# A change to a kernel

A Trainium2 kernel in raw Bass. Each change is traced through the code before it is run; then its result is given, and at the end why.

## The inputs

The reference program's inputs, by name, type and shape:

~~~text
x: float32 [100000, 64]
src: int32 [50000]
dst: int32 [50000]
L0_gnn_W1a: float32 [128, 64]
L0_gnn_b1a: float32 [64]
L0_gnn_W1b: float32 [64, 64]
L0_gnn_b1b: float32 [64]
L0_gnn_gamma1: float32 [64]
L0_gnn_beta1: float32 [64]
L0_gnn_W2a: float32 [128, 64]
L0_gnn_b2a: float32 [64]
L0_gnn_W2b: float32 [64, 64]
L0_gnn_b2b: float32 [64]
L0_gnn_gamma2: float32 [64]
L0_gnn_beta2: float32 [64]
L1_gnn_W1: float32 [64, 128]
L1_gnn_b1: float32 [128]
L1_gnn_W2: float32 [128, 64]
L1_gnn_b2: float32 [64]
~~~

## The kernel

This version passes the check below. Parts that the changes do not touch are left out, as marked.

~~~python
import concourse.bass as bass
import concourse.mybir as mybir
from concourse.alu_op_type import AluOpType as ALU
from contextlib import ExitStack
F32, BF16, I32 = mybir.dt.float32, mybir.dt.bfloat16, mybir.dt.int32
ACT = mybir.ActivationFunctionType
AX = mybir.AxisListType.X
P = 128
N, E, C, HID = 100000, 50000, 64, 128
K = 4
GE = K * P
TILES = -(-E // P)
NG = -(-TILES // (2 * K)) * 2
CH = 4
R = 8
GN = R * P
ND = -(-N // (2 * GN)) * 2
NP = ND * GN
LASTP = (N - (ND - 1) * GN) // R
CB = C + 1
PAD = float(2 ** 20)
EPS = 1e-5
ZA, ZA_FIRST, ZB = 28, 6, NG // 2
ZC = NP * C // P // ZA
assert (ND - 1) * GN < N and LASTP * R == N - (ND - 1) * GN and NG == ND
assert NP * C // P % ZA == 0 and NP // P % ZB == 0 and NP * CB // P // ZB <= ZC
assert CH * P >= NG * K and PAD > N
UNITS = (ND - 2) // 2
LAG = 4
RAW_LOADS = 3 * 3 + 5
EC1, EC2, GCN1, GCN2 = range(4)
def build(nc, x, src, dst, W1a, b1a, W1b, b1b, gamma1, beta1, W2a, b2a, W2b, b2b, gamma2, beta2,
          gW1, gb1, gW2, gb2, out):
    def dram(name, shape):
        return nc.dram_tensor(name, shape, F32, kind="Internal").ap()
    tabA = dram("tabA", (NP, C))
    tabB = dram("tabB", (NP, CB))
    m1e = dram("m1e", (NG * C, GE))
    x1 = dram("x1", (NP, C))
    hs = dram("hs", (NP, C))
    gt = dram("gt", (NP, C))
    def nodes(t, c=C):
        return t.rearrange("(g p r) c -> g p (r c)", p=P, r=R)
    m1e_g = m1e.rearrange("(g c) e -> g c e", c=C)
    tabA_g, tabB_g, x1_g, hs_g, gt_g = (nodes(t) for t in (tabA, tabB, x1, hs, gt))
    FULL = (ND - 1) * GN
    x_g, out_g = nodes(x[0:FULL, :]), nodes(out[0:FULL, :])
    x_last = x[FULL:N, :].rearrange("(p r) c -> p (r c)", r=R)
    out_last = out[FULL:N, :].rearrange("(p r) c -> p (r c)", r=R)
    with ExitStack() as ctx:
        def sb(name, shape, dt=F32):
            return ctx.enter_context(nc.sbuf_tensor(name, shape, dt))
        def sem(name):
            return ctx.enter_context(nc.semaphore(name))
        def two(name, shape, dt=F32):
            return [sb(f"{name}{s}", shape, dt) for s in range(2)]
        zeros = sb("zeros", [P, ZC])
        ident = sb("ident", [P, P])
        ident16 = sb("ident16", [P, P], BF16)
        ones = sb("ones", [P, GE])
        eps = sb("eps", [P, 1])
        raw = sb("raw", [P, 4, CH, P], I32)
        rows = sb("rows", [P, 10, CH, P])
        gidx = sb("gidx", [P, NG, 2 * K], I32)
        sidx = sb("sidx", [P, NG, 2 * K], I32)
        flags = sb("flags", [P, NG, 2 * K], BF16)
        masks = sb("masks", [P, NG, 2 * K])
        Wc = [sb(f"Wc{l}", [P, C]) for l in range(2)]
        Wtmp = sb("Wtmp", [P, 2, C])
        Weff = sb("Weff", [P, C])
        Wb = [sb(f"Wb{l}", [C, C]) for l in range(2)]
        cols = sb("cols", [P, 12])
        B1A, B1B, GA1, BE1, B2A, B2B, GA2, BE2, GB1 = range(9)
        gw1 = sb("gw1", [P, HID])
        gw2 = sb("gw2", [HID, C])
        gb2r = sb("gb2r", [P, C])
        acc = sb("acc", [1, 2, C])
        bn = sb("bn", [P, 8])
        a1, c1, bias2 = sb("a1", [P, 1]), sb("c1", [P, 1]), sb("bias2", [C, 1])
        diag = sb("diag", [C, 2, C])
        bnrow = sb("bnrow", [P, 2, C])
        gi, si = two("gi", [P, 2 * K], I32), two("si", [P, K], I32)
        fl, mk = two("fl", [P, K], BF16), two("mk", [P, K])
        G = two("G", [P, K, 2 * C])
        MF = two("MF", [P, GE])
        xc, sq = two("xc", [P, 2 * K, C]), two("sq", [P, 2 * K, C])
        H = two("H", [P, K, 2 * C])
        XC = [t[:, :, :] for t in xc] + [t[:, :, :].rearrange("p k (a c) -> p (k a) c", a=2) for t in H]
        ln = two("ln", [P, 5, R])
        TS = two("TS", [P, GE])
        A1 = sb("A1", [C, GE])
        A2 = two("A2", [C, GE])
        M = two("M", [CB, GE])
        MT = two("MT", [P, K, 2, CB])
        dis = sb("dis", [P, ND, R])
        deg = two("deg", [P, R])
        DA, DC = two("DA", [P, R, C]), two("DC", [P, R, C])
        X0 = DA + [sb(f"X{s}", [P, R, C]) for s in (2, 3)]
        DB = [sb(f"DB{s}", [P, R, CB]) for s in range(4)]
        U, V = two("U", [P, R, C]), two("V", [P, R, C])
        Z, O = two("Z", [P, R, C]), two("O", [P, R, C])
        X1 = Z + [sb(f"X1{s}", [P, R, C]) for s in (2, 3)]
        HS = O + [sb(f"HS{s}", [P, R, C]) for s in (2, 3)]
        ZT = two("ZT", [P, GE])
        HT = sb("HT", [P, 2, GE])
        iota_i = sb("iota_i", [P, 4, NG], I32)
        steps = sb("steps", [P, 4, NG])
        below = sb("below", [P, NG])
        missing = sb("missing", [P, 2])
        ready = sb("ready", [P, NG])
        units = sb("units", [1, 2, NG + 1])
        plan = sb("plan", [1, NG + 1], I32)
        bank = [ctx.enter_context(nc.psum_tensor(f"bank{b}", [P, GE], F32)) for b in range(8)]
        pT, pU1, pU2, pB, pS = bank[0], bank[3], bank[4], bank[5], [bank[6], bank[7]]
        pF = [bank[1], bank[2]]
        pBk = pB[:, 0:K * CB].rearrange("p (k c) -> p k c", c=CB)
        pFg, pZT, pH, pG = bank[1], [bank[2], bank[3]], [bank[4], bank[6]], bank[7]
        s_held = sem("held")
        s_const, s_ident, s_zero = sem("const_built"), sem("ident_ready"), sem("zero_ready")
        s_raw, s_wts, s_pad = sem("raw_loaded"), sem("weights_loaded"), sem("pad_written")
        s_zA, s_zB = sem("tabA_cleared"), sem("tabB_cleared")
        s_rows, s_rowsT, s_idx = (sem(n) for n in (
            "rows_ready", "rows_turned", "indices_ready"))
        s_iota, s_last, s_ready, s_avail, s_plan = (sem(n) for n in (
            "iota_ready", "last_dst_spread", "ready_marked", "ready_counted", "plan_ready"))
        s_wcat, s_set = sem("weights_stacked"), sem("setup_step")
        s_gi, s_si = [sem(f"gather_idx{s}") for s in range(2)], [sem(f"scatter_idx{s}") for s in range(2)]
        s_g, s_sc = [sem(f"gathered{s}") for s in range(2)], [sem(f"scattered{s}") for s in range(2)]
        s_ml, s_ms = [sem(f"m1e_loaded{s}") for s in range(2)], [sem(f"m1e_stored{s}") for s in range(2)]
        s_fl, s_mk, s_flT = sem("flags_staged"), sem("masks_staged"), sem("flags_spread")
        s_sum, s_mean, s_xc, s_sq, s_ssq, s_std, s_rstd, s_h = (sem(n) for n in (
            "ln_sum", "ln_mean", "ln_centred", "ln_squared", "ln_sumsq", "ln_std", "ln_rstd", "ln_out"))
        s_T, s_TS, s_back = sem("turned"), sem("turned_copied"), sem("dst_spread")
        s_u1, s_a1, s_u2, s_a2 = sem("layer1_sum"), sem("layer1_out"), sem("layer2_sum"), sem("layer2_out")
        s_scan, s_cnt, s_mT, s_mt, s_mq = (sem(n) for n in (
            "scanned", "counted", "result_turned", "result_copied", "result_squared"))
        s_st, s_acc = sem("stats_sum"), sem("stats_added")
        s_bnc = sem("bn_columns")
        s_bn, s_bnsd, s_bnp, s_fold = sem("bn_step"), sem("bn_std"), sem("bn_product"), sem("bn_folded")
        s_ld = [[sem(f"dense_loaded{ph}{s}") for s in range(2 if ph else 4)] for ph in range(3)]
        s_wr = [[sem(f"dense_stored{ph}{s}") for s in range(2 if ph else 4)] for ph in range(3)]
        s_x1w = [sem(f"x1_stored{s}") for s in range(4)]
        s_v, s_x1, s_used, s_o = sem("dense_shifted"), sem("stream_ready"), sem("dense_used"), sem("dense_out")
        s_deg, s_dis, s_dsq, s_drs = sem("degree_root"), sem("dis_ready"), sem("dense_squared"), sem("dense_rstd")
        s_z0, s_z, s_zT, s_zTS = sem("agg_added"), sem("agg_scaled"), sem("agg_turned"), sem("agg_copied")
        s_hm, s_hr, s_gm = sem("hidden_sum"), sem("hidden_out"), sem("gcn_product")
        s_credit = 2
        s_f0, s_f1, s_f2 = sem("final_added"), sem("final_scaled"), sem("final_biased")
        def need(eng, s, value):
            if not (isinstance(value, int) and value <= 0):
                eng.wait_ge(s, value)
        def held(eng):
            eng.sem_inc(s_held, 1)
        def run(eng, step, last=None):
            for h in range(2):
                step(h, 0)
                step(h, 1)
            if last is None:
                with eng.Fori(2, NG // 2) as h:
                    step(h, 0)
                    step(h, 1)
            else:
                with eng.Fori(2, NG // 2 - 1) as h:
                    step(h, 0)
                    step(h, 1)
                step(NG // 2 - 1, 0)
                last(NG // 2 - 1, 1)
        def run_dense(eng, step):
            for h in range(2):
                for s in range(2):
                    step(h, s, 2 * h + s, 1)
            with eng.Fori(1, NG // 4) as q:
                for j in range(4):
                    step(2 * q + j // 2, j % 2, j, q + 1)
            for s in range(2):
                step(NG // 2 - 1, s, s, NG // 4 + 1)
        def done(ph, h, s):
            return NG * ph + 2 * h + s + 1
        def gath(ph, h):
            before = 0 if ph == EC1 else 16 * K * (NG // 2) * (ph + 1)
            return before + 16 * K * (2 if ph == EC1 else 1) * (h + 1)
        def scat(ph, h):
            return 16 * K * ((NG // 2) * ph + h + 1)
        def at(t, h, s):
            return t[bass.ds(2 * h + s, 1), :, :].rearrange("a p f -> p (a f)")
        def flat(t):
            return t[:, :, :].rearrange("p r c -> p (r c)")
        def node_io(h, s, last, tile, whole, part):
            if last:
                return flat(tile)[0:LASTP, :], part
            return flat(tile), at(whole, h, s)
        def group(ph, h, s):
            return 2 * h + s if ph == EC1 else (NG - 1 - s) - 2 * h
        def node_group(v, j):
            if isinstance(v, int) and v == UNITS:
                return 0 if j else ND - 1
            return (ND - 2 - j) - 2 * v
        def rows_of(t, g):
            return t[bass.ds(g, 1), :, :].rearrange("a p f -> p (a f)")
        def plan_at(eng, h):
            if isinstance(h, int) and 2 * h + 1 < LAG:
                return None
            before = eng.value_load(plan[0:1, bass.ds(2 * h + 1, 1)], min_val=0, max_val=UNITS - 1)
            after = eng.value_load(plan[0:1, bass.ds(2 * h + 2, 1)], min_val=0, max_val=UNITS)
            return before, after
        def planned(eng, plan_of_pair, *parts):
            if plan_of_pair is not None:
                before, after = plan_of_pair
                with eng.If(after > before):
                    for part in parts:
                        part(before)
        def run_pairs(eng, pair):
            pair(0)
            pair(1)
            with eng.Fori(2, NG // 2 - 1) as h:
                pair(h)
            pair(NG // 2 - 1)
        def remaining(eng, unit):
            first = eng.value_load(plan[0:1, NG:NG + 1], min_val=0, max_val=UNITS)
            with eng.If(first < UNITS):
                with eng.Fori(first, UNITS) as v:
                    unit(v)
            unit(UNITS)
        block = ctx.enter_context(nc.Block())
        @block.sync
        def _(sp):
            sp.wait_ge(s_pad, 1)
            W = P * (CH - 1)
            T6 = E // P - W
            rest = E - (E // P) * P
            def load_rows(a, v, shift):
                last = rest - max(shift, 0)
                if shift >= 0:
                    full = v[shift:shift + W * P].rearrange("(c t e) -> t c e", t=P, e=P)
                    sp.dma_start(raw[:, a, 0:CH - 1, :], full).then_inc(s_raw, 16)
                else:
                    sp.dma_start(raw[0:1, a, 0, 1:P], v[0:P - 1].rearrange("(t e) -> t e", t=1)).then_inc(s_raw, 16)
                    sp.dma_start(raw[1:P, a, 0, :], v[P - 1:P - 1 + (P - 1) * P].rearrange("(t e) -> t e", e=P)).then_inc(s_raw, 16)
                    sp.dma_start(raw[:, a, 1:CH - 1, :], v[P * P - 1:W * P - 1].rearrange("(c t e) -> t c e", t=P, e=P)).then_inc(s_raw, 16)
                b = W * P + shift
                sp.dma_start(raw[0:T6, a, CH - 1, :], v[b:b + T6 * P].rearrange("(t e) -> t e", e=P)).then_inc(s_raw, 16)
                b += T6 * P
                sp.dma_start(raw[T6:T6 + 1, a, CH - 1, 0:last], v[b:b + last].rearrange("(t e) -> t e", t=1)).then_inc(s_raw, 16)
            load_rows(0, src, 0)
            load_rows(1, dst, 0)
            load_rows(2, dst, 1)
            load_rows(3, dst, -1)
            sp.wait_ge(s_idx, 8)
            def stage(ph, h, s, back):
                need(sp, s_g[s], gath(ph, h - 1) if not (isinstance(h, int) and h == 0 and ph == EC1) else 0)
                held(sp)
                n = 2 * K if ph == EC1 else K
                sp.dma_start(gi[s][:, 0:n], gidx[:, bass.ds(group(ph, h, s), 1), 0:n].rearrange("p a n -> p (a n)")).then_inc(s_gi[s], 16)
            def stage_scatter(ph, h, s):
                need(sp, s_sc[s], scat(ph, h - 1))
                held(sp)
                o = 0 if ph == EC1 else K
                sp.dma_start(si[s][:, :], sidx[:, bass.ds(group(ph, h, s), 1), o:o + K].rearrange("p a n -> p (a n)")).then_inc(s_si[s], 16)
            def edge_loads(ph, unit=None):
                def step(h, s):
                    stage(ph, h, s, 0)
                    if ph == EC1 and s == 1:
                        sp.dma_start(vB[bass.ds(h, 1), :, :].rearrange("a p f -> p (a f)"), zeros[:, 0:NP * CB // P // ZB]).then_inc(s_zB, 16)
                    if ph == EC2:
                        need(sp, s_back, done(ph, h, s) - 2 - NG)
                        sp.dma_start(MF[s][C:P, :], m1e_g[bass.ds(group(ph, h, s), 1), :, :].rearrange("a c e -> c (a e)")).then_inc(s_ml[s], 16)
                    if not (isinstance(h, int) and h == 0):
                        tail(ph, h - 1, s)
                    if ph == EC1 and isinstance(h, int) and (h, s) == (0, 1):
                        load_weights()
                    if unit and s == 1:
                        planned(sp, plan_at(sp, h), unit)
                def tail(ph, h, s):
                    stage_scatter(ph, h, s)
                    if ph == EC1:
                        sp.wait_ge(s_scan, done(ph, h, s))
                        sp.dma_start(m1e_g[bass.ds(group(ph, h, s), 1), :, :].rearrange("a c e -> c (a e)"), M[s][0:C, :]).then_inc(s_ms[s], 16)
                run(sp, step)
                tail(ph, NG // 2 - 1, 0)
                tail(ph, NG // 2 - 1, 1)
            def load_weights():
                for l, (wa, wb) in enumerate(((W1a, W1b), (W2a, W2b))):
                    sp.dma_start(Wc[l][0:C, :], wa[C:2 * C, :]).then_inc(s_wts, 16)
                    sp.dma_start(Wc[l][C:P, :], wa[0:C, :]).then_inc(s_wts, 16)
                    sp.dma_start(Wtmp[C:P, l, :], wa[C:2 * C, :]).then_inc(s_wts, 16)
                    sp.dma_start(Wb[l][:, :], wb[:, :]).then_inc(s_wts, 16)
                for j, v in ((B1A, b1a), (B1B, b1b), (GA1, gamma1), (BE1, beta1), (B2A, b2a), (B2B, b2b),
                             (GA2, gamma2), (BE2, beta2), (GB1, gb1)):
                    sp.dma_start(cols[0:v.shape[0], j:j + 1], v.rearrange("(p a) -> p a", a=1)).then_inc(s_wts, 16)
                sp.dma_start(gw1[0:C, :], gW1[:, :]).then_inc(s_wts, 16)
                sp.dma_start(gw1[C:P, :], gW1[:, :]).then_inc(s_wts, 16)
                sp.dma_start(gw2[:, :], gW2[:, :]).then_inc(s_wts, 16)
                sp.dma_start(gb2r[:, :], gb2.rearrange("(a c) -> a c", a=1).to_broadcast([P, C])).then_inc(s_wts, 16)
            sp.wait_ge(s_zero, 1)
            vB = tabB.rearrange("(z p r) c -> z p (r c)", z=ZB, p=P)
            edge_loads(EC1)
            for s in range(2):
                sp.wait_ge(s_ms[s], 16 * (NG // 2))
            edge_loads(EC2)
            for s in range(2):
                sp.wait_ge(s_sc[s], scat(EC2, NG // 2 - 1))
            def stream_loads(h, s, slot, rounds):
                first = isinstance(h, int) and h < 2
                if not first:
                    sp.wait_ge(s_v, 2 * (2 * h + s - 3))
                    sp.wait_ge(s_deg, 2 * h + s - 3)
                last = isinstance(h, int) and h == NG // 2 - 1 and s == 1
                tile, rows = node_io(h, s, last, X0[slot], x_g, x_last)
                sp.dma_start(tile, rows).then_inc(s_ld[0][slot], 16)
                sp.dma_start(flat(DB[slot]), at(tabB_g, h, s)).then_inc(s_ld[0][slot], 16)
                if not first:
                    stores(h - 2, s, slot)
            def stores(h, s, slot):
                sp.wait_ge(s_x1, 2 * h + s + 1)
                sp.dma_start(at(x1_g, h, s), flat(X1[slot])).then_inc(s_x1w[slot], 16)
                sp.wait_ge(s_o, 2 * h + s + 1)
                sp.dma_start(at(hs_g, h, s), flat(HS[slot])).then_inc(s_wr[0][slot], 16)
            run_dense(sp, stream_loads)
            for s in range(2):
                stores(NG // 2 - 2, s, 2 + s)
            for s in range(2):
                stores(NG // 2 - 1, s, s)
            def gcn_loads(v):
                for j in range(2):
                    sp.wait_ge(s_used, 2 * v + j - 1 + s_credit)
                    held(sp)
                    for t, d in ((DA, hs_g), (DC, tabA_g)):
                        sp.dma_start(flat(t[j]), rows_of(d, node_group(v, j))).then_inc(s_ld[1][j], 16)
            def final_loads(v):
                for j in range(2):
                    sp.wait_ge(s_o, 2 * ND + 2 * v + j - 1)
                    held(sp)
                    for t, d in ((DA, gt_g), (DC, tabA_g), (V, x1_g)):
                        sp.dma_start(flat(t[j]), rows_of(d, node_group(v, j))).then_inc(s_ld[2][j], 16)
            sp.wait_ge(s_plan, 1)
            edge_loads(GCN1, gcn_loads)
            for s in range(2):
                sp.wait_ge(s_sc[s], scat(GCN1, NG // 2 - 1))
            remaining(sp, gcn_loads)
            for s in range(4):
                sp.wait_ge(s_x1w[s], 16 * len(range(s, NG, 4)))
            for s in range(2):
                sp.wait_ge(s_wr[1][s], 16 * (UNITS + 2))
            edge_loads(GCN2, final_loads)
            for s in range(2):
                sp.wait_ge(s_sc[s], scat(GCN2, NG // 2 - 1))
            remaining(sp, final_loads)
            for s in range(2):
                sp.wait_ge(s_wr[2][s], 16 * (UNITS + 2))
        @block.gpsimd
        def _(pool):
            pool.iota(iota_i[:, 0, :], pattern=[[1, NG]], base=0, channel_multiplier=0).then_inc(s_iota, 1)
            pool.iota(iota_i[:, 1, :].rearrange("p (h s) -> p h s", s=2), pattern=[[1, NG // 2], [1, 2]], base=-1, channel_multiplier=0).then_inc(s_iota, 1)
            pool.iota(iota_i[:, 2, :], pattern=[[0, NG]], base=(ND - 3) * GN, channel_multiplier=-2 * GN).then_inc(s_iota, 1)
            pool.iota(iota_i[:, 3, :].rearrange("p (h s) -> p h s", s=2), pattern=[[0, NG // 2], [1, 2]], base=0, channel_multiplier=0).then_inc(s_iota, 1)
            pool.memset(ident[:, :], 0.0).then_inc(s_const, 1)
            pool.wait_ge(s_const, 1)
            pool.affine_select(out=ident[:, :], in_=ident[:, :], compare_op=ALU.not_equal, fill=1.0,
                               base=0, pattern=[[-1, P]], channel_multiplier=1).then_inc(s_ident, 1)
            def edges(ph):
                table = {EC1: x, EC2: tabA, GCN1: hs, GCN2: gt}[ph]
                target = tabB if ph == EC2 else tabA
                width = CB if ph == EC2 else C
                def gather(h, s):
                    pool.wait_ge(s_gi[s], 16 * ((NG // 2) * ph + h + 1))
                    need(pool, s_xc if ph == EC1 else s_T, done(ph, h, s) - 2)
                    held(pool)
                    for k in range(K):
                        for side in range(2 if ph == EC1 else 1):
                            pool.indirect_dma_start(
                                out=G[s][:, k, side * C:(side + 1) * C], out_offset=None, in_=table[:, :],
                                in_offset=bass.IndirectOffsetOnAxis(ap=gi[s][:, side * K + k:side * K + k + 1], axis=0),
                            ).then_inc(s_g[s], 16)
                def scatter(h, s):
                    pool.wait_ge(s_si[s], 16 * ((NG // 2) * ph + h + 1))
                    pool.wait_ge(s_mt, done(ph, h, s))
                    held(pool)
                    for k in range(K):
                        pool.indirect_dma_start(
                            out=target[:, :], out_offset=bass.IndirectOffsetOnAxis(ap=si[s][:, k:k + 1], axis=0),
                            in_=MT[s][:, k, 0, 0:width], in_offset=None, bounds_check=N - 1, oob_is_err=False,
                        ).then_inc(s_sc[s], 16)
                def step(h, s):
                    gather(h, s)
                    if not (isinstance(h, int) and h == 0):
                        scatter(h - 1, s)
                if ph == EC1:
                    for h, s in ((0, 0), (0, 1), (1, 0), (1, 1), (2, 0)):
                        gather(h, s)
                    pool.wait_ge(s_zA, 16 * ZA)
                    for s in range(2):
                        scatter(0, s)
                    scatter(1, 0)
                    gather(2, 1)
                    scatter(1, 1)
                    with pool.Fori(3, NG // 2) as h:
                        step(h, 0)
                        step(h, 1)
                else:
                    run(pool, step)
                scatter(NG // 2 - 1, 0)
                scatter(NG // 2 - 1, 1)
                for s in range(2):
                    pool.wait_ge(s_sc[s], scat(ph, NG // 2 - 1))
            edges(EC1)
            pool.wait_ge(s_zB, 16 * ZB)
            edges(EC2)
            pool.wait_ge(s_fold, 2)
            def shift(h, s, slot, rounds):
                pool.wait_ge(s_ld[0][slot], 32 * rounds)
                need(pool, s_x1, done(0, h, s) - 2)
                pool.tensor_tensor(U[s][:, :, :], DB[slot][:, :, 0:C], bnrow[:, 0:1, :].to_broadcast([P, R, C]), ALU.mult).then_inc(s_v, 1)
                pool.tensor_tensor(V[s][:, :, :], X0[slot][:, :, :], bnrow[:, 1:2, :].to_broadcast([P, R, C]), ALU.add).then_inc(s_v, 1)
            run_dense(pool, shift)
            for s in range(4):
                pool.wait_ge(s_wr[0][s], 16 * len(range(s, NG, 4)))
            edges(GCN1)
            for s in range(2):
                pool.wait_ge(s_wr[1][s], 16 * (UNITS + 2))
            edges(GCN2)
        @block.scalar
        def _(act):
            def edges(ph, first_half=(), second_half=(), after_pair=()):
                conv = ph in (EC1, EC2)
                width = CB if ph == EC2 else C
                def front(h, s):
                    n = done(ph, h, s)
                    if ph == EC1:
                        act.wait_ge(s_xc, n)
                        need(act, s_ssq, n - 2)
                        act.activation(sq[s][:, :, :], xc[s][:, :, :], ACT.Square).then_inc(s_sq, 1)
                        act.wait_ge(s_ssq, n)
                        act.activation(ln[s][:, 3, :], ln[s][:, 2, :], ACT.Sqrt, bias=eps[:, :], scale=1.0 / C).then_inc(s_std, 1)
                    act.wait_ge(s_T, n)
                    if conv:
                        need(act, s_u1, n - 2)
                    else:
                        need(act, s_scan, n - 2)
                    p = P if ph == EC1 else C
                    act.activation(TS[s][0:p, :], pT[0:p, :], ACT.Copy).then_inc(s_TS, 1)
                def result(h, s):
                    n = done(ph, h, s)
                    act.wait_ge(s_mT, n)
                    need(act, s_sc[s], scat(ph, h - 1))
                    if conv:
                        need(act, s_st, n - 2)
                    act.activation(MT[s][:, :, 0, 0:width], pBk[:, :, 0:width], ACT.Copy).then_inc(s_mt, 1)
                    if conv:
                        act.activation(MT[s][:, :, 1, 0:C], pBk[:, :, 0:C], ACT.Square).then_inc(s_mq, 1)
                def layer1(h, s):
                    n = done(ph, h, s)
                    act.wait_ge(s_u1, n)
                    need(act, s_u2, n - 1)
                    act.activation(A1[:, :], pU1[0:C, :], ACT.Relu,
                                   bias=cols[0:C, B1A:B1A + 1] if ph == EC1 else bias2[:, :]).then_inc(s_a1, 1)
                def layer2(h, s):
                    n = done(ph, h, s)
                    act.wait_ge(s_u2, n)
                    need(act, s_scan, n - 2)
                    b = B1B if ph == EC1 else B2B
                    act.activation(A2[s][:, :], pU2[0:C, :], ACT.Relu, bias=cols[0:C, b:b + 1]).then_inc(s_a2, 1)
                def step(h, s):
                    first = isinstance(h, int) and h == 0 and s == 0
                    prev = (h, 0) if s == 1 else (h - 1, 1)
                    front(h, s)
                    if conv and not first:
                        layer2(*prev)
                    if conv:
                        layer1(h, s)
                    if not first:
                        result(*prev)
                def gcn_pair(h):
                    step(h, 0)
                    this = plan_at(act, h) if first_half else None
                    planned(act, this, *first_half)
                    previous = None if isinstance(h, int) and h == 0 else plan_at(act, h - 1)
                    planned(act, previous, *after_pair)
                    step(h, 1)
                    planned(act, this, *second_half)
                if conv:
                    run(act, step)
                    layer2(NG // 2 - 1, 1)
                else:
                    run_pairs(act, gcn_pair)
                result(NG // 2 - 1, 1)
                if not conv:
                    planned(act, plan_at(act, NG // 2 - 1), *after_pair)
            act.wait_ge(s_zero, 1)
            act.wait_ge(s_raw, 16 * RAW_LOADS)
            wA = NP * C // P // ZA
            vA = tabA.rearrange("(z p r) c -> z p (r c)", z=ZA, p=P)
            for z in range(ZA):
                if z == ZA_FIRST:
                    for s in range(2):
                        act.wait_ge(s_gi[s], 16)
                act.dma_start(vA[z], zeros[:, 0:wA]).then_inc(s_zA, 16)
            act.wait_ge(s_wts, 16 * 21)
            def deviation(steps):
                act.wait_ge(s_bn, steps)
                act.activation(bn[0:C, 4:5], bn[0:C, 3:4], ACT.Sqrt, bias=eps[0:C, :]).then_inc(s_bnsd, 1)
            edges(EC1)
            deviation(4)
            act.wait_ge(s_fold, 1)
            edges(EC2)
            deviation(8 + 5 + 2 + 4)
            def prev_of(h, s):
                return (h, 0) if s == 1 else (h - 1, 1)
            def prev_slot(slot, rounds):
                return (slot - 1, rounds) if slot else (3, rounds - 1)
            def deviation_rows(h, s):
                act.wait_ge(s_ssq, NG + 2 * h + s + 1)
                act.activation(ln[s][:, 3, :], ln[s][:, 2, :], ACT.Sqrt, bias=eps[:, :], scale=1.0 / C).then_inc(s_std, 1)
            def normal_rows(h, s, slot, rounds):
                act.wait_ge(s_drs, 2 * h + s + 1)
                if not (isinstance(h, int) and h < 2):
                    act.wait_ge(s_wr[0][slot], 16 * (rounds - 1))
                for r in range(R):
                    last = act.activation(HS[slot][:, r, :], XC[slot][:, r, :], ACT.Relu, scale=ln[s][:, 4, r:r + 1])
                last.then_inc(s_o, 1)
            def stream(h, s, slot, rounds):
                n = 2 * h + s + 1
                first = isinstance(h, int) and h == 0 and s == 0
                act.wait_ge(s_ld[0][slot], 32 * rounds)
                need(act, s_dis, n - 2)
                act.activation(deg[s][:, :], DB[slot][:, :, C:CB].rearrange("p r c -> p (r c)"), ACT.Sqrt, bias=ones[:, 0:1]).then_inc(s_deg, 1)
                if not first:
                    deviation_rows(*prev_of(h, s))
                act.wait_ge(s_xc, NG + n)
                act.activation(sq[s][:, :, :], XC[slot], ACT.Square).then_inc(s_dsq, 1)
                if not first:
                    normal_rows(*prev_of(h, s), *prev_slot(slot, rounds))
            run_dense(act, stream)
            deviation_rows(NG // 2 - 1, 1)
            normal_rows(NG // 2 - 1, 1, 1, NG // 4 + 1)
            count = lambda v, j: 2 * v + j + 1 + s_credit
            def copy_turned(v):
                for j in range(2):
                    act.wait_ge(s_zT, count(v, j))
                    act.wait_ge(s_hm, 2 * (count(v, j) - 2))
                    act.activation(ZT[j][:, :], pZT[j][:, :], ACT.Copy).then_inc(s_zTS, 1)
            def hidden(j):
                def part(v):
                    act.wait_ge(s_gm, count(v, j) - 1)
                    for half in range(2):
                        act.wait_ge(s_hm, 2 * count(v, j) - 1 + half)
                        act.activation(HT[:, half, :], pH[half][:, :], ACT.Relu, bias=cols[:, GB1:GB1 + 1]).then_inc(s_hr, 1)
                return part
            def store_gt(j):
                def part(v):
                    act.wait_ge(s_o, ND + 2 * v + j + 1)
                    act.dma_start(rows_of(gt_g, node_group(v, j)), flat(O[j])).then_inc(s_wr[1][j], 16)
                return part
            def gcn_unit(v):
                for part in (copy_turned, hidden(0), hidden(1), store_gt(0), store_gt(1)):
                    part(v)
            def store_output(v):
                for j in range(2):
                    act.wait_ge(s_o, 2 * ND + 2 * v + j + 1)
                    if isinstance(v, int) and j == 0:
                        act.dma_start(out_last, flat(O[j])[0:LASTP, :]).then_inc(s_wr[2][j], 16)
                    else:
                        act.dma_start(rows_of(out_g, node_group(v, j)), flat(O[j])).then_inc(s_wr[2][j], 16)
            act.sem_inc(s_zTS, s_credit)
            act.sem_inc(s_hr, 2 * s_credit)
            for s in range(2):
                act.sem_inc(s_wr[1][s], 16)
                act.sem_inc(s_wr[2][s], 16)
            act.wait_ge(s_plan, 1)
            edges(GCN1, (copy_turned, hidden(0)), (hidden(1), store_gt(0)), (store_gt(1),))
            remaining(act, gcn_unit)
            edges(GCN2, after_pair=(store_output,))
            remaining(act, store_output)
        @block.vector
        def _(dve):
            dve.memset(raw[:, 0, :, :], 0)
            dve.memset(raw[:, 1:4, :, :], int(PAD)).then_inc(s_pad, 1)
            dve.memset(zeros[:, :], 0.0).then_inc(s_zero, 1)
            done_set = [0]
            def chain(ins):
                done_set[0] += 1
                ins.then_inc(s_set, 1)
                dve.wait_ge(s_set, done_set[0])
            chain(dve.memset(ones[:, :], 1.0))
            chain(dve.memset(eps[:, :], EPS))
            chain(dve.memset(acc[:, :, :], 0.0))
            dve.wait_ge(s_ident, 1)
            chain(dve.tensor_copy(ident16[:, :], ident[:, :]))
            dve.wait_ge(s_raw, 16 * RAW_LOADS)
            SRC, DST, SE, SS, EQP, EQN, ME, MS, CUR, TMP = range(10)
            dve.tensor_copy(rows[:, SRC, :, :], raw[:, 0, :, :])
            chain(dve.tensor_copy(rows[:, CUR, :, :], raw[:, 1, :, :]))
            chain(dve.tensor_copy(rows[:, TMP, :, :], raw[:, 3, :, :]))
            chain(dve.tensor_tensor(rows[:, EQP, :, :], rows[:, CUR, :, :], rows[:, TMP, :, :], ALU.is_equal))
            chain(dve.tensor_copy(rows[:, TMP, :, :], raw[:, 2, :, :]))
            chain(dve.tensor_tensor(rows[:, EQN, :, :], rows[:, CUR, :, :], rows[:, TMP, :, :], ALU.is_equal))
            dve.tensor_scalar(rows[:, DST, :, :], rows[:, CUR, :, :], float(N - 1), None, ALU.min)
            dve.scalar_tensor_tensor(rows[:, SS, :, :], rows[:, EQP, :, :], PAD, rows[:, CUR, :, :], ALU.mult, ALU.add)
            chain(dve.scalar_tensor_tensor(rows[:, SE, :, :], rows[:, EQN, :, :], PAD, rows[:, CUR, :, :], ALU.mult, ALU.add))
            dve.tensor_scalar(rows[:, ME, :, :], rows[:, SE, :, :], float(N), None, ALU.is_lt)
            dve.tensor_scalar(rows[:, MS, :, :], rows[:, SS, :, :], float(N), None, ALU.is_lt).then_inc(s_rows, 1)
            dve.wait_ge(s_rowsT, 1)
            turned = ((gidx, 0, SRC), (gidx, K, DST), (sidx, 0, SE), (sidx, K, SS),
                      (flags, 0, EQP), (flags, K, EQN), (masks, 0, ME), (masks, K, MS))
            for t, o, a in turned:
                dve.tensor_copy(t[:, :, o:o + K], bank[a][:, 0:NG * K].rearrange("p (g k) -> p g k", k=K)).then_inc(s_idx, 1)
            dve.wait_ge(s_idx, len(turned))
            dve.wait_ge(s_iota, 4)
            chain(dve.tensor_copy(steps[:, :, :], iota_i[:, :, :]))
            dve.wait_ge(s_last, 1)
            chain(dve.tensor_scalar(below[:, :], bank[0][:, K - 1:NG * K:K], steps[:, 2, 0:1], None, ALU.is_lt))
            chain(dve.tensor_reduce(missing[:, 0:1], below[:, :], AX, ALU.add))
            chain(dve.tensor_scalar(missing[:, 1:2], missing[:, 0:1], -1.0, float(NG - 1 + LAG), ALU.mult, ALU.add))
            dve.tensor_scalar(ready[:, :], steps[:, 0, :], missing[:, 1:2], None, ALU.is_ge).then_inc(s_ready, 1)
            dve.wait_ge(s_avail, 1)
            chain(dve.tensor_tensor(units[:, 0, 0:NG], bank[1][0:1, 0:NG], steps[0:1, 1, :], ALU.min))
            chain(dve.tensor_scalar(units[:, 0, 0:NG], units[:, 0, 0:NG], 0.0, None, ALU.max))
            chain(dve.memset(units[:, 1, 0:1], 0.0))
            chain(dve.tensor_tensor_scan(units[:, 1, 1:NG + 1], steps[0:1, 3, :], units[:, 0, 0:NG], 0.0, ALU.add, ALU.min))
            dve.tensor_copy(plan[:, :], units[:, 1, :]).then_inc(s_plan, 1)
            dve.wait_ge(s_wts, 16 * 21)
            for l in range(2):
                dve.tensor_tensor(Wc[l][C:P, :], Wc[l][C:P, :], Wtmp[C:P, l, :], ALU.subtract).then_inc(s_wcat, 1)
            def edges(ph, this_mid=(), this_end=(), next_pair=()):
                conv = ph in (EC1, EC2)
                fo = 0 if ph == EC1 else K
                def stage_flags(h, s):
                    need(dve, s_flT, done(ph, h, s) - 2)
                    held(dve)
                    dve.tensor_copy(fl[s][:, :], flags[:, bass.ds(group(ph, h, s), 1), fo:fo + K].rearrange("p a k -> p (a k)")).then_inc(s_fl, 1)
                def front(h, s):
                    n = done(ph, h, s)
                    stage_flags(h, s)
                    if ph == EC1:
                        rowsG = G[s][:, :, :].rearrange("p k (a c) -> p (k a) c", a=2)
                        rowsH = H[s][:, :, :].rearrange("p k (a c) -> p (k a) c", a=2)
                        dve.wait_ge(s_g[s], gath(ph, h))
                        dve.tensor_reduce(ln[s][:, 0, :], rowsG, AX, ALU.add).then_inc(s_sum, 1)
                        dve.wait_ge(s_sum, n)
                        dve.tensor_scalar(ln[s][:, 1, :], ln[s][:, 0, :], 1.0 / C, None, ALU.mult).then_inc(s_mean, 1)
                        dve.wait_ge(s_mean, n)
                        dve.tensor_tensor(xc[s][:, :, :], rowsG, ln[s][:, 1, :].unsqueeze(2).to_broadcast([P, 2 * K, C]), ALU.subtract).then_inc(s_xc, 1)
                        dve.wait_ge(s_sq, n)
                        dve.tensor_reduce(ln[s][:, 2, :], sq[s][:, :, :], AX, ALU.add).then_inc(s_ssq, 1)
                        dve.wait_ge(s_std, n)
                        dve.reciprocal(ln[s][:, 4, :], ln[s][:, 3, :]).then_inc(s_rstd, 1)
                        dve.wait_ge(s_rstd, n)
                        need(dve, s_T, n - 2)
                        dve.scalar_tensor_tensor(rowsH, xc[s][:, :, :], 0.0, ln[s][:, 4, :].unsqueeze(2).to_broadcast([P, 2 * K, C]), ALU.max, ALU.mult).then_inc(s_h, 1)
                    if ph == EC2:
                        first = isinstance(h, int) and h == 0 and s == 0
                        dve.wait_ge(s_ml[s], 16 * (h + 1))
                        dve.wait_ge(s_flT, n)
                        dve.wait_ge(s_u1, n - 2)
                        if not first:
                            dve.wait_ge(s_back, n - 1 - NG)
                        dve.tensor_tensor_scan(TS[s][C:P, ::-1], pF[s][C:P, ::-1], MF[s][C:P, ::-1],
                                               0.0 if first else TS[1 - s][C:P, 0:1], ALU.mult, ALU.max).then_inc(s_back, 1)
                def scan(h, s):
                    n = done(ph, h, s)
                    first = isinstance(h, int) and h == 0 and s == 0
                    dve.wait_ge(s_flT, n)
                    need(dve, s_mT, n - 2)
                    need(dve, s_scan, n - 1)
                    if conv:
                        need(dve, s_st, n - 2)
                        held(dve)
# ... lines 667 to 684 left out
                def add_stats(h, s):
                    n = done(ph, h, s)
                    dve.wait_ge(s_st, n)
                    need(dve, s_acc, n - 1)
                    dve.tensor_tensor(acc[:, :, :], acc[:, :, :], pS[s][0:1, 0:2 * C].rearrange("p (j c) -> p j c", j=2), ALU.add).then_inc(s_acc, 1)
                def conv_step(h, s):
                    front(h, s)
                    if not (isinstance(h, int) and h == 0 and s == 0):
                        scan(*((h, 0) if s == 1 else (h - 1, 1)))
                    if s == 1 and not (isinstance(h, int) and h < 1):
                        add_stats(h - 1, 0)
                    if s == 0 and not (isinstance(h, int) and h < 2):
                        add_stats(h - 2, 1)
                def gcn_pair(h):
                    last = isinstance(h, int) and h == NG // 2 - 1
                    this = plan_at(dve, h)
                    following = plan_at(dve, h + 1) if next_pair and not last else None
                    stage_flags(h, 1)
                    scan(h, 0)
                    planned(dve, this, *this_mid)
                    if not last:
                        stage_flags(h + 1, 0)
                    scan(h, 1)
                    planned(dve, following, *next_pair)
                    planned(dve, this, *this_end)
# ... lines 710 to 720 left out
            def bn_chain(ins):
                bn_steps[0] += 1
                ins.then_inc(s_bn, 1)
                dve.wait_ge(s_bn, bn_steps[0])
# ... lines 725 to 755 left out
            def squares(h, s):
                dve.wait_ge(s_dsq, 2 * h + s + 1)
                dve.tensor_reduce(ln[s][:, 2, :], sq[s][:, :, :], AX, ALU.add).then_inc(s_ssq, 1)
            def factors(h, s):
                n = 2 * h + s + 1
                m = NG + n
                d = dis[:, bass.ds(2 * h + s, 1), :].rearrange("p a r -> p (a r)")
                dve.wait_ge(s_std, m)
                dve.reciprocal(ln[s][:, 4, :], ln[s][:, 3, :]).then_inc(s_rstd, 1)
                dve.wait_ge(s_rstd, m)
                dve.wait_ge(s_dis, n)
                need(dve, s_o, n - 2)
                dve.tensor_tensor(ln[s][:, 4, :], ln[s][:, 4, :], d, ALU.mult).then_inc(s_drs, 1)
# ... lines 769 to 794 left out
            def dis_rows(v, j):
                return dis[:, bass.ds(node_group(v, j), 1), :].rearrange("p a r -> p (a r)").unsqueeze(2).to_broadcast([P, R, C])
            def gcn_operands(v):
                n = lambda j: 2 * v + j + 1 + s_credit
                for j in range(2):
                    dve.wait_ge(s_ld[1][j], 32 * (v + 1))
                    dve.tensor_tensor(U[j][:, :, :], DA[j][:, :, :], DC[j][:, :, :], ALU.add).then_inc(s_used, 1)
                    dve.wait_ge(s_used, n(j))
                    dve.wait_ge(s_zT, n(j) - 2)
                    held(dve)
                    dve.tensor_tensor(Z[j][:, :, :], U[j][:, :, :], dis_rows(v, j), ALU.mult).then_inc(s_z, 1)
            def gcn_result(j):
                def part(v):
                    dve.wait_ge(s_gm, 2 * v + j + 1 + s_credit)
                    dve.wait_ge(s_wr[1][j], 16 * (v + 1))
                    held(dve)
                    dve.tensor_tensor(O[j][:, :, :], pG[:, :].rearrange("p (r c) -> p r c", c=C), dis_rows(v, j), ALU.mult).then_inc(s_o, 1)
                return part
            def final_operands(v):
                n = lambda j: 2 * v + j + 1
                for j in range(2):
                    dve.wait_ge(s_ld[2][j], 48 * (v + 1))
                    dve.tensor_tensor(U[j][:, :, :], DA[j][:, :, :], DC[j][:, :, :], ALU.add).then_inc(s_f0, 1)
                    dve.wait_ge(s_f0, n(j))
                    held(dve)
                    dve.tensor_tensor(Z[j][:, :, :], U[j][:, :, :], dis_rows(v, j), ALU.mult).then_inc(s_f1, 1)
            def final_results(v):
                n = lambda j: 2 * v + j + 1
                for j in range(2):
                    dve.wait_ge(s_f1, n(j))
                    dve.tensor_tensor(U[j][:, :, :], Z[j][:, :, :], gb2r[:, :].unsqueeze(1).to_broadcast([P, R, C]), ALU.add).then_inc(s_f2, 1)
                    dve.wait_ge(s_f2, n(j))
                    dve.wait_ge(s_wr[2][j], 16 * (v + 1))
                    dve.scalar_tensor_tensor(O[j][:, :, :], U[j][:, :, :], 0.0, V[j][:, :, :], ALU.max, ALU.add).then_inc(s_o, 1)
            def gcn_unit(v):
                for part in (gcn_operands, gcn_result(0), gcn_result(1)):
                    part(v)
            def final_unit(v):
                final_operands(v)
                final_results(v)
# ... lines 835 to 857 left out
                def spread_flags(h, s):
                    n = done(ph, h, s)
                    pe.wait_ge(s_fl, n)
                    need(pe, s_scan, n - 2 if conv else n - 1)
                    for k in range(K):
                        last = pe.matmul((pF[s] if conv else pFg)[:, k * P:(k + 1) * P], fl[s][:, k:k + 1].to_broadcast([P, P]), ident16[:, :], start=True, stop=True)
                    last.then_inc(s_flT, 1)
# ... lines 865 to 878 left out
                def turn_result(h, s):
                    n = done(ph, h, s)
                    pe.wait_ge(s_scan, n)
                    need(pe, s_mt, n - 1)
                    if conv:
                        need(pe, s_mq, n - 1)
                    held(pe)
                    for k in range(K):
                        last = pe.transpose(pBk[:, k, 0:width], M[s][0:width, k * P:(k + 1) * P], ident[0:width, 0:width])
                    last.then_inc(s_mT, 1)
                def stats(h, s):
                    n = done(ph, h, s)
                    pe.wait_ge(s_mk, n)
                    pe.wait_ge(s_mq, n)
                    need(pe, s_acc, n - 2)
                    for k in range(K):
                        last = pe.matmul(pS[s][0:1, 0:2 * C], mk[s][:, k:k + 1], MT[s][:, k, :, 0:C], start=k == 0, stop=k == K - 1)
                    last.then_inc(s_st, 1)
                def layer1(h, s):
                    n = done(ph, h, s)
                    pe.wait_ge(s_TS, n)
                    if ph == EC2:
                        pe.wait_ge(s_back, n - NG)
                    need(pe, s_a1, n - 1)
                    pe.matmul(pU1[0:C, :], (Wc[0] if ph == EC1 else Weff)[:, :], TS[s][:, :], start=True, stop=True).then_inc(s_u1, 1)
                def layer2(h, s):
                    n = done(ph, h, s)
                    pe.wait_ge(s_a1, n)
                    need(pe, s_a2, n - 1)
                    held(pe)
                    pe.matmul(pU2[0:C, :], Wb[0 if ph == EC1 else 1][:, :], A1[:, :], start=True, stop=True).then_inc(s_u2, 1)
# ... lines 910 to 926 left out
                def gcn_pair(h):
                    step(h, 0)
                    this = plan_at(pe, h) if first_half else None
                    planned(pe, this, *first_half)
                    step(h, 1)
                    planned(pe, this, *second_half)
# ... lines 933 to 957 left out
            def turn_sums(v):
                for j in range(2):
                    pe.wait_ge(s_z, count(v, j))
                    pe.wait_ge(s_zTS, count(v, j) - 2)
                    for i in range(R // 2):
                        last = pe.transpose(pZT[j][:, i * P:(i + 1) * P], Z[j][:, 2 * i:2 * i + 2, :].rearrange("p r c -> p (r c)"), ident[:, :])
                    last.then_inc(s_zT, 1)
            def products(j):
                def part(v):
                    n = count(v, j)
                    pe.wait_ge(s_zTS, n)
                    for half in range(2):
                        pe.wait_ge(s_hr, 2 * (n - 1) - 1 + half)
                        pe.matmul(pH[half][:, :], gw1[half * C:(half + 1) * C, :], ZT[j][half * C:(half + 1) * C, :], start=True, stop=True).then_inc(s_hm, 1)
                    pe.wait_ge(s_o, ND + 2 * v + j)
                    for r in [*range(0, R, 2), *range(1, R, 2)]:
                        if r < 2:
                            pe.wait_ge(s_hr, 2 * n - 1 + r)
                        last = pe.matmul(pG[:, r * C:(r + 1) * C], HT[:, r % 2, (r // 2) * P:(r // 2 + 1) * P], gw2[:, :], start=True, stop=True)
                    last.then_inc(s_gm, 1)
                return part
            def gcn_unit(v):
                for part in (turn_sums, products(0), products(1)):
                    part(v)
# ... lines 982 to 987 left out
_INS = ["x", "src", "dst", "L0_gnn_W1a", "L0_gnn_b1a", "L0_gnn_W1b", "L0_gnn_b1b", "L0_gnn_gamma1", "L0_gnn_beta1",
        "L0_gnn_W2a", "L0_gnn_b2a", "L0_gnn_W2b", "L0_gnn_b2b", "L0_gnn_gamma2", "L0_gnn_beta2",
        "L1_gnn_W1", "L1_gnn_b1", "L1_gnn_W2", "L1_gnn_b2"]
def kernel(**inputs):
# ... lines 992 to 997 left out
    for name in _INS:
        a = _np.ascontiguousarray(inputs[name])
        arrays[f"in_{name}"] = a
        args.append(nc.dram_tensor(f"in_{name}", a.shape, _mybir.dt.from_np(a.dtype), kind="ExternalInput").ap())
    args.append(nc.dram_tensor("out_0", (N, C), F32, kind="ExternalOutput").ap())
# ... lines 1003 to 1006 left out
~~~

## The check

Each version is built for the chip and then run in the instruction-level simulator with its race detector on. The run must end, and the outputs must be finite and agree with the reference within bounds. A version can fail by a data race, a semaphore race, a deadlock, NaN or inf, wrong values, a read of memory that it has not written, or a refusal by the build. The simulator fills memory that was never written with NaN and refuses most reads of bytes that still belong to an earlier tile. The race detector takes semaphore waits and drains, with what follows from them, as order. Queue order serves between TensorE's matmuls and transposes, except in the row-tile case below; on another engine it does not order a compute instruction's write after an earlier compute instruction's read, whatever the distance. It also counts as data races, when nothing orders them, two engines on one PSUM bank and 32-partition quadrant, reads included; two matmuls from different row tiles of one tiling mode into one bank and quadrant; and two Pool instructions in which different Q7 cores both read or both write the same 16 partitions, the cores being counted from each operand's start partition. A wait on an engine's compute instruction covers its earlier compute instructions. Most reads of SBUF or PSUM bytes last written under another tensor's name are refused, padding included.

## Change 1, to the kernel above

~~~diff
--- before.py
+++ after.py
@@ -118,7 +118,7 @@
         s_held = sem("held")
         s_const, s_ident, s_zero = sem("const_built"), sem("ident_ready"), sem("zero_ready")
         s_raw, s_wts, s_pad = sem("raw_loaded"), sem("weights_loaded"), sem("pad_written")
-        s_zA, s_zB = sem("tabA_cleared"), sem("tabB_cleared")
+        s_zA, s_zB = [sem(f"tabA_cleared{z}") for z in range(2)], sem("tabB_cleared")
         s_rows, s_rowsT, s_idx = (sem(n) for n in (
             "rows_ready", "rows_turned", "indices_ready"))
         s_iota, s_last, s_ready, s_avail, s_plan = (sem(n) for n in (
@@ -387,7 +387,8 @@
                 if ph == EC1:
                     for h, s in ((0, 0), (0, 1), (1, 0), (1, 1), (2, 0)):
                         gather(h, s)
-                    pool.wait_ge(s_zA, 16 * ZA)
+                    for z in range(2):
+                        pool.wait_ge(s_zA[z], 16 * (ZA // 2))
                     for s in range(2):
                         scatter(0, s)
                     scatter(1, 0)
@@ -493,7 +494,9 @@
                 if z == ZA_FIRST:
                     for s in range(2):
                         act.wait_ge(s_gi[s], 16)
-                act.dma_start(vA[z], zeros[:, 0:wA]).then_inc(s_zA, 16)
+                if z > ZA_FIRST:
+                    act.wait_ge(s_zA[z % 2], 16 * (z // 2))
+                act.dma_start(vA[z], zeros[:, 0:wA]).then_inc(s_zA[z % 2], 16)
             act.wait_ge(s_wts, 16 * 21)
             def deviation(steps):
                 act.wait_ge(s_bn, steps)
~~~

### Trace

1. The hunks in order.
 - Declarations: `s_zA` becomes a list of two semaphores, `tabA_cleared0` and `tabA_cleared1`; `s_zB` stays single.
 - Pool, `edges(EC1)`: one wait of `16 * ZA` = 448 becomes two waits of `16 * (ZA // 2)` = 224.
 - Scalar clearing loop: for `z > ZA_FIRST` a wait on `s_zA[z % 2]` for `16 * (z // 2)` precedes the DMA, and each DMA increments `s_zA[z % 2]`. No buffer, bank, shape or address changes.

2. Unpacking and names. `s_zA, s_zB = [sem(...) for z in range(2)], sem("tabB_cleared")` is a two-element tuple on the right, so `s_zA` is a list and `s_zB` a semaphore. Both new names are unique among the printed ones. The comprehension's `z` does not leak. The printed semaphores add up to 99 before the change and 100 after, against the 256 on the core that the Trainium skill's overview gives, of which some are reserved.

3. Remaining uses of the old name. The printed uses of `s_zA` are Pool's wait and the Scalar loop, both converted to an index. `s_zB` is still incremented by `.then_inc(s_zB, 16)` on sync and awaited as `pool.wait_ge(s_zB, 16 * ZB)`. The omitted lines lie in the Vector and Tensor blocks and in the host wrapper; they cannot be inspected here.

4. Do the counts in the Scalar loop match what has been issued? `ZA` is 28, `ZA_FIRST` is 6.
 - z = 0 to 6 issue without the new wait: even 0, 2, 4, 6 on semaphore 0 (total 64), odd 1, 3, 5 on semaphore 1 (total 48).
 - z = 7 waits semaphore 1 for 16 * 3 = 48. Exactly 1, 3, 5 supply that.
 - z = 8 waits semaphore 0 for 16 * 4 = 64, supplied by 0, 2, 4, 6.
 - z = 17 waits semaphore 1 for 128, supplied by 1, 3, ..., 15, eight DMAs.
 - z = 27 waits semaphore 1 for 208, supplied by 1, 3, ..., 25, thirteen DMAs.
 Every threshold equals the total of all same-parity DMAs issued so far, so none asks for an increment not yet issued.

5. Can different increments meet one wait? The Trainium skill's DMA page warns that a DMA raises its semaphore in parts, so two DMAs in flight on one semaphore can fill a smaller threshold early. Here several are in flight on one semaphore at the start (four even ones), but z = 8 asks for 64, their full sum, and z = 10 is issued only after z = 8's own 16 has completed the 80. From z = 7 on at most one DMA per semaphore runs beyond a threshold already met. No partial count can satisfy a wait, so the suspicion closes on `16 * (z // 2)`.

6. Is Pool's wait complete? 28 DMAs split into 14 even and 14 odd, `28 // 2` = 14, final value 224 on each semaphore. Waiting 224 on both means all 28 slices have landed before `scatter(0, 0)` writes `tabA`. The order between the clear and the scatter equals the earlier one; later readers of `tabA`, such as `edges(EC2)` on Pool, follow `pool.wait_ge(s_sc[s], scat(ph, NG // 2 - 1))`.

7. Could the longer Scalar stall deadlock? At z = 6 Scalar waits `s_gi[s]` for 16, given by the sync engine's `stage(EC1, 0, s)` after `s_idx`, which does not need Scalar's later work. Sync's part before those DMAs needs `s_zero` and `s_idx`, fed by the Vector and Tensor setup. The new waits depend only on DMAs that Scalar itself has already issued, whose source `zeros` was covered by `act.wait_ge(s_zero, 1)`. DMA engines wait on no semaphore, so these complete.
 Meanwhile Pool's early gathers need `s_xc`. `gather(1, 0)` needs 1, and `gather(2, 0)` needs 3, which requires Vector to pass `s_sq` and `s_std` from Scalar's `front`. Scalar reaches that after the loop and `s_wts`, whose loads sync issues in `step(0, 1)`. None of these gates the clearing DMAs, since Scalar waits for `s_wts` and `s_xc` only after the loop; Pool's wait on `s_zA` sits after its first five gathers. No cycle forms.

8. Neighbours on Scalar. The added instruction is a plain sequencer wait before a DMA start; nothing was removed ahead of `act.wait_ge(s_wts, 16 * 21)`. The slices `vA[z]` are disjoint and `zeros` is only read, so overlapping DMAs conflict on no bytes.

9. Weighing. No fault is found. The riskiest access is Pool's first scatter into `tabA`, closed by the two waits `16 * (ZA // 2)` that cover all 28 clears. The likeliest hidden trouble would be a use of `s_zA` in an omitted line, which nothing printed suggests. The forecast is that the version passes, with the clearing merely throttled to two DMAs in flight.

Verdict before the run: it passes the check (chance of passing: 96 in 100).

### Result

The version passed the check.

## Why change 1 passed

A near version failed with a semaphore race:

~~~text
SemaphoreRace: Activation (I-2046) waits for semaphore $107 tabA_cleared >= 96, which can be met by Activation (I-2036) (incremented it to 16), Activation (I-2037) (incremented it to 32), Activation (I-2038) (incremented it to 48), Activation (I-2039) (incremented it to 64), Activation (I-2040) (incremented it to 80), Activation (I-2041) (incremented it to 96) and also by Activation (I-2037) (incremented it to 32), Activation (I-2038) (incremented it to 48), Activation (I-2039) (incremented it to 64), Activation (I-2040) (incremented it to 80), Activation (I-2041) (incremented it to 96), Activation (I-2044) (incremented it to 112): on hardware the wait may pass after either.
~~~

From that version to this one:

~~~diff
--- before.py
+++ after.py
@@ -119,5 +119,5 @@
         s_const, s_ident, s_zero = sem("const_built"), sem("ident_ready"), sem("zero_ready")
         s_raw, s_wts, s_pad = sem("raw_loaded"), sem("weights_loaded"), sem("pad_written")
-        s_zA, s_zB = sem("tabA_cleared"), sem("tabB_cleared")
+        s_zA, s_zB = [sem(f"tabA_cleared{z}") for z in range(2)], sem("tabB_cleared")
         s_rows, s_rowsT, s_idx = (sem(n) for n in (
             "rows_ready", "rows_turned", "indices_ready"))
@@ -388,5 +388,6 @@
                     for h, s in ((0, 0), (0, 1), (1, 0), (1, 1), (2, 0)):
                         gather(h, s)
-                    pool.wait_ge(s_zA, 16 * ZA)
+                    for z in range(2):
+                        pool.wait_ge(s_zA[z], 16 * (ZA // 2))
                     for s in range(2):
                         scatter(0, s)
@@ -495,6 +496,6 @@
                         act.wait_ge(s_gi[s], 16)
                 if z > ZA_FIRST:
-                    act.wait_ge(s_zA, 16 * (z - 1))
-                act.dma_start(vA[z], zeros[:, 0:wA]).then_inc(s_zA, 16)
+                    act.wait_ge(s_zA[z % 2], 16 * (z // 2))
+                act.dma_start(vA[z], zeros[:, 0:wA]).then_inc(s_zA[z % 2], 16)
             act.wait_ge(s_wts, 16 * 21)
             def deviation(steps):
~~~

The change could most easily break at a wait below the total already issued on its semaphore. The code keeps `act.wait_ge(s_zA[z % 2], 16 * (z // 2))` exact: before z = 7, semaphore 1 has three DMAs (z = 1, 3, 5) and the wait asks 48; before z = 8, semaphore 0 has four and the wait asks 64; before z = 27, semaphore 1 has thirteen and the wait asks 208. Only one set of increments can meet each. Pool's two waits of `16 * (ZA // 2)` = 224 cover fourteen DMAs each.

The near version kept one semaphore and waited `16 * (z - 1)`. Before z = 7 seven DMAs had been issued, worth 112, while the wait asked 96. The message shows two sets of six that meet it: one with I-2036 and without I-2044, one the reverse. I-2036 and I-2044 are likely z = 0 and z = 6.

The deciding rule is the message's: one wait may not be met by different increments. The Trainium skill's DMA page supports it: the DMAs of one issuing engine do not complete in FIFO order, and partial counts of DMAs sharing a semaphore do not say which data landed.

From z = 8 on, both designs let 16 increments of earlier DMAs stay outstanding; splitting by parity makes them those of one known DMA.

On a chip. No chip run of this version is shown, and a pass in the simulator leaves that open.

The trace in hindsight. The forecast was right. Steps 4 and 5 decided it by comparing each threshold with the same-parity total; recounted, 48, 64, 128 and 208 hold, as do the 99 and 100 semaphores of step 2.

Step 5 has a slip: "From z = 7 on at most one DMA per semaphore runs beyond a threshold already met." On semaphore 0 no threshold is met until z = 8; the right start is z = 8. The conclusion stands, because z = 8 waits for all 64. Step 9's "two DMAs in flight" likewise does not hold from the start: before z = 7 no wait on `s_zA` throttles the first seven.

Step 3 rested partly on left-out lines for other uses of `s_zA`; the pass settles that doubt, and the deadlock question of step 7 for the simulator.

To carry over. When DMAs in flight share a semaphore and a wait is added to throttle them, check that each threshold equals everything issued on that semaphore so far, leaving out only increments ordered after the ones it counts; to leave one DMA outstanding, alternate between two semaphores.
